# A change to a kernel

A Trainium2 kernel in raw Bass. Each change is traced through the code before it is run; then its result is given, and at the end why.

## The inputs

From the reference program:

~~~python
kernel_name = 'mk_prb_d1_jaxref_r4_3783dc'
_drawn_inputs = setup_inputs
def setup_inputs(seed: int=0):
    np.random.seed(seed)
    _w = jnp.asarray
    def _L0_attn_setup():
        import jax, jax.numpy as jnp
        import numpy as np
        DIM = 256
        H = 16
        HD = DIM // H
        BS = 64
        SPARSITY = 0.95
        SCALE = HD ** (-0.5)
        key = jax.random.key(seed)
        k1, k2, k3 = jax.random.split(key, 3)
        B, N = (2, 512)
        x = jax.random.normal(k1, (B, N, DIM), jnp.float32)
        qkv_w = jax.random.normal(k2, (3 * DIM, DIM), jnp.float32) * DIM ** (-0.5)
        proj_w = jax.random.normal(k3, (DIM, DIM), jnp.float32) * DIM ** (-0.5)
        proj_b = jnp.zeros((DIM,), jnp.float32)
        return {'x': x, 'qkv_w': qkv_w, 'proj_w': proj_w, 'proj_b': proj_b}
    _L0_attn_in = _L0_attn_setup()
    def _L0_ffn_setup():
        import jax, jax.numpy as jnp
        import numpy as np
        B, S, D = (2, 512, 256)
        E, K, F = (16, 2, 128)
        FS = 256
        key = jax.random.key(seed)
        ks = jax.random.split(key, 8)
        def w(k, shape, fan_in):
            return jax.random.normal(k, shape, jnp.float32) / np.sqrt(fan_in).astype(np.float32)
        return {'x': jax.random.normal(ks[0], (B, S, D), jnp.float32), 'Wr': w(ks[1], (D, E), D), 'Wg': w(ks[2], (E, D, F), D), 'Wu': w(ks[3], (E, D, F), D), 'Wd': w(ks[4], (E, F, D), F), 'Sg': w(ks[5], (D, FS), D), 'Su': w(ks[6], (D, FS), D), 'Sd': w(ks[7], (FS, D), FS)}
    _L0_ffn_in = _L0_ffn_setup()
    _d = {'L0_attn_x': _L0_attn_in['x'], 'L0_attn_qkv_w': _L0_attn_in['qkv_w'], 'L0_attn_proj_w': _L0_attn_in['proj_w'], 'L0_attn_proj_b': _L0_attn_in['proj_b'], 'L0_ffn_Wr': _L0_ffn_in['Wr'], 'L0_ffn_Wg': _L0_ffn_in['Wg'], 'L0_ffn_Wu': _L0_ffn_in['Wu'], 'L0_ffn_Wd': _L0_ffn_in['Wd'], 'L0_ffn_Sg': _L0_ffn_in['Sg'], 'L0_ffn_Su': _L0_ffn_in['Su'], 'L0_ffn_Sd': _L0_ffn_in['Sd']}
    _x0 = _d['L0_attn_x']
    _d['L0_attn_x'] = jax.random.normal(jax.random.fold_in(jax.random.key(seed), 1), (16, 512, 256), dtype=_x0.dtype)
    del _x0
    return _d
def setup_inputs(seed=0):
    import zlib
    import numpy as np
    out = dict(_drawn_inputs(seed))
    spreads = {'L0_attn_proj_b': (0.0, 0.1)}
    factors = {}
    for name, (base, spread) in spreads.items():
        noise = np.random.default_rng([zlib.crc32(name.encode()), seed]).standard_normal(out[name].shape)
        drawn = base * np.exp(spread * noise) if base else spread * noise
        out[name] = jnp.asarray(drawn.astype(out[name].dtype))
    for name, factor in factors.items():
        out[name] = (out[name] * factor).astype(out[name].dtype)
    return out
~~~

## The kernel

This version passes the check below. Parts that the changes do not touch are left out, as marked.

~~~python
from contextlib import ExitStack
import concourse.bass as bass
from concourse import mybir
ALU = mybir.AluOpType
ACT = mybir.ActivationFunctionType
AX = mybir.AxisListType.X
F32 = mybir.dt.float32
F32R = mybir.dt.float32r
I32 = mybir.dt.int32
P = 128
MASKED = -float(2 ** 100)
LN_EPS = 1e-5
class Order:
    def __init__(self, engine, sem, base=0):
        self.engine, self.sem, self.base, self.n = engine, sem, base, 0
# ... lines 16 to 20 left out
def f32(ap):
    return ap.bitcast(F32)
class Shapes:
    def __init__(self, x, qkv_wT, Wr, Wg, Sg):
        self.B, self.N, self.D = x.shape
        self.T = self.B * self.N
        self.KD = self.D // P
        self.TB = self.N // P
# ... lines 29 to 31 left out
        self.H, self.HD = 16, self.D // 16
        self.BS = 64
        self.M = self.N // self.BS
# ... lines 35 to 38 left out
def phase_route(nc, sh, dram, keep):
    B, N, D, KD, TB, NT, E = sh.B, sh.N, sh.D, sh.KD, sh.TB, sh.NT, sh.E
    ST, M = sh.SLOT_TILES, sh.M
    with ExitStack() as ctx:
        def sb(name, shape, dt=F32):
            return ctx.enter_context(nc.sbuf_tensor(name, shape, dt))
        def ps(name, shape=(P, 512)):
            return ctx.enter_context(nc.psum_tensor(name, list(shape), F32))
        def sem(name):
            return ctx.enter_context(nc.semaphore(name))
# ... lines 49 to 75 left out
        before = sb("before", [P, P])
# ... lines 77 to 85 left out
        exp_ready = sem("exp_ready")
# ... lines 87 to 109 left out
        def _(sp):
# ... lines 111 to 115 left out
            def step(b, i, load):
                ready, at, nxt = sp.snap(b + 1), sp.snap(b), sp.snap(b + 2)
# ... lines 118 to 129 left out
        def route_pairs(order):
# ... lines 131 to 152 left out
            v.tensor_tensor(r["pairs"][:].rearrange("p (e t) -> p t e", e=E), r["hot0"][:], r["hot1"][:],
                            ALU.add).then_inc(pairs_ready, 1)
# ... lines 155 to 169 left out
            do(v.scalar_tensor_tensor(out=r["base"][:], in0=r["begin"][:], scalar=float(P), in1=ahead[:, :, 0],
                                      op0=ALU.mult, op1=ALU.subtract))
# ... lines 172 to 181 left out
                do(v.tensor_reduce(r["slot"][:, j, :], r["cand"][:], AX, ALU.add))
            do(v.tensor_copy(keep["slot"][:], r["slot"][:]))
# ... lines 184 to 193 left out
            Q, G, W = ST // 2, sh.GATE_LAG, sh.DOWN_LAG
# ... lines 195 to 203 left out
        def _(pool):
# ... lines 205 to 220 left out
            nc.gpsimd.affine_select(out=keep["ident"][:], in_=keep["ident"][:], compare_op=ALU.not_equal, fill=1.0,
                                    base=0, pattern=[[-1, P]], channel_multiplier=1).then_inc(ident_made, 1)
            nc.gpsimd.affine_select(out=before[:], in_=before[:], compare_op=ALU.is_gt, fill=0.0,
                                    base=0, pattern=[[1, P]], channel_multiplier=-1).then_inc(ident_made, 1)
# ... lines 225 to 335 left out
                nc.tensor.matmul(ps_before[c][:], before[:], route["pairs"][:, cols], start=True, stop=True)
                last = nc.tensor.matmul(ps_all[c][:], ones[:], route["pairs"][:, cols], start=True, stop=True)
# ... lines 338 to 365 left out
def past(b, n):
    return not isinstance(b, int) or b >= n
# ... lines 368 to 381 left out
def phase_shared(nc, sh, dram, keep):
    B, N, D, KD, TB, NT, FS = sh.B, sh.N, sh.D, sh.KD, sh.TB, sh.NT, sh.FS
    M, BS, H, HD = sh.M, sh.BS, sh.H, sh.HD
    HG = P // HD
    KF = FS // P
    with ExitStack() as ctx:
        def sb(name, shape, dt=F32):
            return ctx.enter_context(nc.sbuf_tensor(name, shape, dt))
        def sem(name):
            return ctx.enter_context(nc.semaphore(name))
        def two(name, shape, dt=F32):
            return [sb(f"{name}{i}", shape, dt) for i in range(2)]
# ... lines 394 to 405 left out
        hh = [two(f"sh_hh{f}_", [P, N], F32R) for f in range(KF)]
        hl = [two(f"sh_hl{f}_", [P, N], F32R) for f in range(KF)]
        ps_gu = [[ctx.enter_context(nc.psum_tensor(f"sh_ps_gu{f}{g}", [P, N], F32)) for g in range(2)]
# ... lines 409 to 430 stand in the diff
        x_here = [sem(f"sh_x_here{i}") for i in range(2)]
# ... lines 432 to 449 left out
        def _(sp):
            for g, w in enumerate((dram["Sg"], dram["Su"])):
                sp.dma_start(w_in[:, :, g, :], w.rearrange("(k p) f -> p k f", p=P)).then_inc(w_here, 16)
            sp.dma_start(wd_in[:], dram["Sd"].rearrange("(k p) d -> p k d", p=P)).then_inc(w_here, 16)
            sp.dma_start(bias[:], dram["proj_b"].broadcast_to([P, D])).then_inc(w_here, 16)
            sp.dma_start(qkv_in[:], dram["qkv_wT"].rearrange("(k p) d -> p k d", p=P)[:, :, 0:2 * D]).then_inc(qkv_here, 16)
            for i in range(2):
                sp.dma_start(x_in[i][:], one(x_tok[i:i + 1])).then_inc(x_here[i], 16)
            def store_x(b, i):
                ready, at = (b + 1, b) if isinstance(b, int) else (sp.snap(b + 1), sp.snap(b))
                sp.wait_ge(xh_ready, ready)
                sp.wait_ge(xl_ready, ready)
# ... lines 462 to 472 stand in the diff
                sp.dma_start(one(part_tok[bass.ds(at, 1)]), part[i][:]).then_inc(part_stored[i], 16)
            def load(b, i):
                used, at = (b - 1, b) if isinstance(b, int) else (sp.snap(b - 1), sp.snap(b))
                sp.wait_ge(xb_ready, used)
                sp.dma_start(x_in[i][:], one(x_tok[bass.ds(at, 1)])).then_inc(x_here[i], 16)
# ... lines 478 to 482 left out
            with sp.Fori(2, B // 2) as h:
                for i in range(2):
# ... lines 485 to 512 stand in the diff
            def step(h, i):
                if past(h, 2):
                    pool.wait_ge(in_table[i], (h // 2 if isinstance(h, int) else h_half[0]) * (2 * G * 16))
                nc.gpsimd.tensor_copy(stage_place[i][:], keep["place"][:, :, bass.ds(h * G, G)]).then_inc(staged, 1)
                nc.gpsimd.tensor_copy(stage_token[i][:], keep["token"][:, bass.ds(h * G, G)]).then_inc(staged, 1)
# ... lines 518 to 532 left out
            for i in range(2):
                pool.wait_ge(in_table[i], (S // 2) * 2 * G * 16)
        @block.scalar
        def _(act):
            act.wait_ge(w_here, 64)
            nc.scalar.copy(w_part[0][:], w_in[:])
            nc.scalar.copy(wd_part[0][:], wd_in[:]).then_inc(w_high, 1)
            def high_x(b, i, before):
                if past(b, 2):
# ... lines 542 to 554 stand in the diff
                    act.wait_ge(gs_ready, KF * b - KF + f + 1)
                nc.scalar.activation(th[f][:], ps_gu[f][0][:], ACT.Tanh, scale=0.5).then_inc(tanh_ready, 1)
            def high_h(b, i, f):
# ... lines 558 to 560 left out
                nc.scalar.copy(hh[f][i][:], hid[f][:]).then_inc(hh_ready, 1)
            def step(b, hb, i):
                if not isinstance(b, int) or b < B - 1:
                    high_x(b + 1, 1 - i, hb + i)
                for f in range(KF):
# ... lines 566 to 573 stand in the diff
            with act.Fori(2, B // 2 - 1) as h:
                for i in range(2):
# ... lines 576 to 596 stand in the diff
                order = Order(dve, select_order)
                dve.wait_ge(c_in_psum, 1)
                order.done(nc.vector.tensor_reduce(c_top[:], ps_c[:], AX, ALU.max))
                order.wait()
                order.done(nc.vector.tensor_tensor(kept[:], ps_c[:], c_top[:].unsqueeze(2).broadcast_to([P, B, M]), ALU.is_ge))
# ... lines 602 to 608 stand in the diff
                    dve.wait_ge(gu_in_psum, KF * b - KF)
                    dve.wait_ge(x_stored[i], 32 * before)
                nc.vector.tensor_tensor(xl[i][:], keep["xT"][:, :, bass.ds(b * N, N)], f32(xh[i][:]),
                                        ALU.subtract).then_inc(xl_ready, 1)
            def hidden(b, f):
                dve.wait_ge(tanh_ready, KF * b + f + 1)
                nc.vector.scalar_tensor_tensor(out=gs[f][:], in0=th[f][:], scalar=1.0, in1=ps_gu[f][0][:],
                                               op0=ALU.add, op1=ALU.mult).then_inc(gs_ready, 1)
# ... lines 617 to 620 left out
                nc.vector.scalar_tensor_tensor(out=hid[f][:], in0=gs[f][:], scalar=0.5, in1=ps_gu[f][1][:],
                                               op0=ALU.mult, op1=ALU.mult).then_inc(hid_ready, 1)
# ... lines 623 to 625 left out
            def add_bias(b, hb, i):
                dve.wait_ge(x_here[i], 16 * hb + 16)
# ... lines 628 to 661 left out
        def _(pe):
# ... lines 663 to 669 left out
            def block_scores():
                pe.wait_ge(sums_ready, 1)
# ... lines 672 to 678 stand in the diff
            def gate_up(b, i):
# ... lines 680 to 708 left out
def phase_experts(nc, sh, dram, keep):
    D, KD, E, F, ST = sh.D, sh.KD, sh.E, sh.F, sh.SLOT_TILES
# ... lines 711 to 713 left out
    with ExitStack() as ctx:
        def sb(name, shape, dt=F32):
            return ctx.enter_context(nc.sbuf_tensor(f"ex_{name}", shape, dt))
        def ps(name, shape):
            return ctx.enter_context(nc.psum_tensor(f"ex_{name}", shape, F32))
        def sem(name):
            return ctx.enter_context(nc.semaphore(f"ex_{name}"))
# ... lines 721 to 757 left out
        def _(sp):
# ... lines 759 to 770 left out
            def step(p, i):
                i = i % 2
                at = p * (2 * P) if isinstance(p, int) else sp.snap(p * (2 * P))
                ready = p + 1 if isinstance(p, int) else sp.snap(p + 1)
# ... lines 775 to 795 left out
        def _(act):
# ... lines 797 to 824 left out
            half = [None]
# ... lines 826 to 874 left out
        def _(pe):
# ... lines 876 to 914 left out
            group = [None]
# ... lines 916 to 939 left out
def phase_attention(nc, sh, dram, keep):
    B, N, D, KD, TB, H, HD, M = sh.B, sh.N, sh.D, sh.KD, sh.TB, sh.H, sh.HD, sh.M
    G = 4
    Q = H // G
# ... lines 944 to 950 stand in the diff
    U = B * J
    WORK = ((1, "qk", 0), (2, "top", 0), (3, "qk", 1), (5, "o", 0), (7, "turn", 0), (9, "turn", 1), (10, "top", 1),
            (11, "qk", 2), (13, "o", 1), (15, "qk", 3), (17, "final", 0), (18, "top", 2), (19, "final", 1), (21, "o", 2),
            (23, "v", 0), (25, "v", 1), (26, "top", 3), (29, "o", 3))
    with ExitStack() as ctx:
        def sb(name, shape, dt=F32):
            return ctx.enter_context(nc.sbuf_tensor(f"at_{name}", shape, dt))
        def ps(name, shape):
            return ctx.enter_context(nc.psum_tensor(f"at_{name}", shape, F32))
        def sem(name):
            return ctx.enter_context(nc.semaphore(f"at_{name}"))
        ring = [ps(f"ring{i}", [P, 2, N]) for i in range(RING)]
        ps_pv = ps("ps_pv", [P, N])
        ps_work = ps("ps_work", [P, N])
        stack = [[sb(f"stack{s}{r}", [P, 4, N], F32R) for r in range(3)] for s in range(2)]
        pt = [sb(f"pt{t}", [P, G, N]) for t in range(TB)]
        w_part, wp_part = keep["qkv_part"], keep["proj_part"]
        vx = [sb(f"vx{i}", [P, TB, H, 2 * HD]) for i in range(3)]
        xh, xl = sb("xh", [P, KD, N], F32R), sb("xl", [P, KD, N], F32R)
# ... lines 970 to 976 stand in the diff
        on_raw = [sb(f"on_raw{c}", [P, N]) for c in range(KD)]
        on_part = [sb(f"on_part{x}", [P, KD, N], F32R) for x in range(2)]
        part = sb("part", [P, TB, D])
# ... lines 980 to 986 stand in the diff
            sem("qk_in_psum"), sem("raw_ready"), sem("split_high"), sem("split_ready"))
        qk_out = [sem(f"qk_out{g}") for g in range(KD)]
        stack_here = [sem(f"stack_here{g}") for g in range(KD)]
        s_in_psum, s_max = sem("s_in_psum"), sem("s_max")
        top_in_psum, top_high, top_low = sem("top_in_psum"), sem("top_high"), sem("top_low")
        top_here = [sem(f"top_here{i}") for i in range(2)]
        st_in_psum, exp_ready = sem("st_in_psum"), sem("exp_ready")
# ... lines 994 to 996 left out
        on_in_psum, turn_ready, on_high, on_low = sem("on_in_psum"), sem("turn_ready"), sem("on_high"), sem("on_low")
# ... lines 998 to 1003 stand in the diff
        one = lambda ap: ap.rearrange("o p t d -> (o p) t d")
# ... lines 1005 to 1017 left out
        def at(j, first, last):
# ... lines 1019 to 1023 left out
        def group(c, q):
            return (2 * c + q // 2) % 3
        @block.sync
        def _(sp):
            def val(x):
                return x if isinstance(x, int) else sp.snap(x)
            def load_x(b):
                here, used = val(b), val(2 * b)
                if past(b, 1):
                    sp.wait_ge(v_in_psum, used)
# ... lines 1034 to 1081 stand in the diff
                sp.dma_start(one(out_tok[bass.ds(here, 1)]), part[:]).then_inc(out_stored, 16)
            def load_part(b):
                here, stored = val(b), val(16 * b)
                if past(b, 1):
# ... lines 1086 to 1126 stand in the diff
        @block.gpsimd
# ... lines 1128 to 1133 stand in the diff
            for i in range(3):
                nc.gpsimd.memset(vx[i][:], 0.0).then_inc(ones_made, 1)
            pool.wait_ge(ones_made, 4)
# ... lines 1137 to 1149 stand in the diff
                                        ALU.subtract).then_inc(split_ready, 1)
            def split_on(b, c):
# ... lines 1152 to 1157 stand in the diff
                                        ALU.subtract).then_inc(on_low, 1)
            def gather_y(b):
                if past(b, 1):
                    pool.wait_ge(added, 4 * b)
                nc.gpsimd.tensor_copy(stage[:], keep["slot"][:, :, bass.ds(TB * b, TB)]).then_inc(staged, 1)
                pool.wait_ge(staged, 1)
# ... lines 1164 to 1169 stand in the diff
            def add_y(b):
                pool.wait_ge(y_here, 2 * TB * 16 * (b + 1))
                for j in range(2):
                    nc.gpsimd.tensor_tensor(
                        yg[j][:], yg[j][:],
                        keep["weight"][:, j, bass.ds(TB * b, TB)].unsqueeze(2).broadcast_to([P, TB, D]),
                        ALU.mult).then_inc(added, 1)
                pool.wait_ge(part_here, 16 * b + 16)
# ... lines 1178 to 1187 stand in the diff
                    split_on(b - 1, 0)
# ... lines 1189 to 1199 left out
        def _(act):
            def raw_qk(b, which):
                act.wait_ge(qk_in_psum, QK * b + which + 1)
                if past(b, 1) or which >= 2:
                    act.wait_ge(split_ready, QK * b + which - 1)
                nc.scalar.copy(qk_raw[which % 2][:], ps_work[:]).then_inc(raw_ready, 1)
            def take_v(b, c, o):
                act.wait_ge(v_in_psum, 2 * b + o + 1)
                nc.scalar.copy(vx[c][:, 2 * o:2 * o + 2, :, 0:HD],
                               ps_work[:].rearrange("p (t h d) -> p t h d", t=2, h=H)).then_inc(v_ready, 1)
            def raw_on(b, c):
# ... lines 1211 to 1213 left out
                nc.scalar.copy(on_raw[c][:], ps_work[:]).then_inc(turn_ready, 1)
            def take_pv(u):
# ... lines 1216 to 1218 left out
                nc.scalar.copy(o_unit[:], ps_pv[:]).then_inc(pv_ready, 1)
            def exp_pair(b, c, j):
                n, t, pair = J * b + j, j % HALF // 2, j % 2
                act.wait_ge(st_in_psum, n + 1)
                if pair == 0 and past(n, HALF):
# ... lines 1224 to 1230 stand in the diff
                take_v(0, 0, o)
            def body(b, c, first=False, last=False):
                for j in range(J):
# ... lines 1234 to 1249 left out
        def _(dve):
            v = nc.vector
            def max_pair(b, slot, m, u, k):
# ... lines 1253 to 1257 left out
                v.tensor_reduce(cols[:, :, TB * pair + t], slot[0][:], AX, ALU.max).then_inc(s_max, 1)
            def take_top(u, q, past_use):
                i = q % 2
# ... lines 1261 to 1269 stand in the diff
                dve.wait_ge(ot_in_psum, u + 1)
                o = ps_work[:].rearrange("p (t g c) -> p t g c", t=TB, g=G)
                if past(u, 1):
                    dve.wait_ge(on_ready, u)
                v.reciprocal(rec[:], o[:, :, :, HD]).then_inc(rec_ready, 1)
# ... lines 1275 to 1277 left out
                v.tensor_tensor(on[:, :, q * G * HD:(q + 1) * G * HD].rearrange("p t (g d) -> p t g d", g=G),
                                o[:, :, :, 0:HD], rec[:].unsqueeze(3).broadcast_to([P, TB, G, HD]),
                                ALU.mult).then_inc(on_ready, 1)
            def add_final(b, o):
                dve.wait_ge(added, 4 * (b + 1))
                dve.wait_ge(fin_in_psum, 2 * b + o + 1)
                rows = part[:, 2 * o:2 * o + 2, :].rearrange("p t d -> p (t d)")
                v.tensor_tensor(rows, ps_work[:], rows, ALU.add).then_inc(fin_ready, 1)
# ... lines 1286 to 1289 left out
            def body(b, c, first=False, last=False):
                for j in range(J):
                    q = j // HALF
                    if not (last and q >= 2):
                        max_pair(b, (s_slot(c, j), q % 2), J * b + j + 2 * HALF, Q * b + q + 2, j % HALF)
# ... lines 1295 to 1301 stand in the diff
                            take_o(b - 1, Q - 1)
# ... lines 1303 to 1309 left out
        def _(pe):
            def qk(b, which):
# ... lines 1312 to 1340 left out
            def top_by_query(u, q):
                pe.wait_ge(s_max, HALF * u + HALF)
                nc.tensor.transpose(ps_work[0:G * TB, 0:P], top[q % 2][:], keep["ident"][:]).then_inc(top_in_psum, 1)
# ... lines 1344 to 1348 left out
            def work_free(b, name, which):
                if name == "qk":
                    pe.wait_ge(raw_ready, QK * (b + 1) + which + 1)
                elif name == "v":
                    pe.wait_ge(v_ready, 2 * (b + 1) + which + 1)
                elif name == "top":
                    pe.wait_ge(top_low, Q * b + which + 2)
                elif name == "o":
                    pe.wait_ge(on_ready, Q * b + which)
# ... lines 1358 to 1360 left out
                    pe.wait_ge(fin_ready, 2 * b + (which - 1))
# ... lines 1362 to 1368 stand in the diff
                    last = nc.tensor.matmul(slot[:, half, :], stack[0][r][rows, pl, t * P:(t + 1) * P],
                                            stack[1][r][rows, pl, :], start=True, stop=True)
                last.then_inc(s_in_psum, 1)
# ... lines 1372 to 1378 stand in the diff
                    last = nc.tensor.matmul(slot[:, half, :], stack[1][r][rows, pl, t * P:(t + 1) * P],
                                            stack[0][r][rows, pl, :], start=True, stop=True)
                last.then_inc(st_in_psum, 1)
            def pv(b, c, q, t):
                u = Q * b + q
                pe.wait_ge(exp_ready, 2 * (TB * u + t + 1))
# ... lines 1385 to 1389 left out
                for g in range(G):
# ... lines 1391 to 1397 stand in the diff
                qk(0, which)
            for o in range(2):
                pe.wait_ge(*((v_ready, 1) if o else (raw_ready, QK)))
# ... lines 1401 to 1408 left out
            def body(b, c, first=False, last=False):
                for j in range(J):
                    q, n = j // HALF, J * b + j
                    ahead = not (last and q >= 2)
                    if isinstance(n, int) and n + 2 * HALF - 2 >= U:
                        pe.wait_ge(exp_ready, n - 2)
                    else:
                        pe.wait_ge(s_max, n + 2 * HALF - 1)
# ... lines 1417 to 1427 left out
                    for name, which in at(j, first, last):
                        earlier = [w for k, *w in WORK if present(*w, first, last)]
                        here = earlier.index([name, which])
# ... lines 1431 to 1450 left out
            pe.wait_ge(on_ready, Q * B - 1)
            o_by_token(Q * B - 1)
            for c in range(KD):
                pe.wait_ge(*((turn_ready, KD * (B - 1) + 1) if c else (on_ready, Q * B)))
# ... lines 1455 to 1458 left out
def build(nc, x, qkv_wT, proj_wT, proj_b, Wr, Wg, Wu, Wd, Sg, Su, Sd, out, phases=9):
    sh = Shapes(x, qkv_wT, Wr, Wg, Sg)
    dram = dict(x=x, qkv_wT=qkv_wT, proj_wT=proj_wT, proj_b=proj_b, Wr=Wr, Wg=Wg, Wu=Wu, Wd=Wd, Sg=Sg, Su=Su,
                Sd=Sd, out=out)
    def scratch(name, shape, dt=F32):
        dram[name] = nc.dram_tensor(f"scratch_{name}", list(shape), dt, kind="Internal").ap()
# ... lines 1465 to 1476 stand in the diff
        keep = dict(
            ident=sb("ident", [P, P]),
            slot=sb("slot", [P, 2, sh.NT], I32),
# ... lines 1480 to 1485 stand in the diff
            keep["xT"] = inner.enter_context(nc.sbuf_tensor("xT_all", [P, sh.KD, sh.T], F32))
            keep["xsum"] = inner.enter_context(nc.sbuf_tensor("xsum", [P, sh.KD, sh.B * sh.M], F32))
# ... lines 1488 to 1496 left out
def kernel(L0_attn_x, L0_attn_qkv_w, L0_attn_proj_w, L0_attn_proj_b, L0_ffn_Wr, L0_ffn_Wg, L0_ffn_Wu, L0_ffn_Wd,
           L0_ffn_Sg, L0_ffn_Su, L0_ffn_Sd):
# ... lines 1499 to 1505 stand in the diff
    nc = bacc.Bacc("TRN2", target_bir_lowering=False, num_devices=1)
    args = [nc.dram_tensor(n, a.shape, mybir.dt.from_np(a.dtype), kind="ExternalInput").ap()
# ... lines 1508 to 1511 left out
~~~

## The check

Each version is built for the chip and then run in the instruction-level simulator with its race detector on. The run must end, and the outputs must be finite and agree with the reference within bounds. A version can fail by a data race, a semaphore race, a deadlock, NaN or inf, wrong values, a read of memory that it has not written, or a refusal by the build. The simulator fills memory that was never written with NaN and refuses most reads of bytes that still belong to an earlier tile.

## Change 1, to the kernel above

~~~diff
--- before.py
+++ after.py
@@ -409,22 +409,20 @@
                  for f in range(KF)]
         ps_out = [ctx.enter_context(nc.psum_tensor(f"sh_ps_out{i}", [P, 2, D], F32)) for i in range(TB // 2)]
         qkv_in = sb("sh_qkv_in", [P, KD, 2 * D])
-        own_head = sb("sh_own_head", [P, HG])
+        own_all = sb("sh_own_all", [P, 2, 4, HD])
+        own_head = sb("sh_own_head", [P, 2, 4])
         eye_all = sb("sh_eye_all", [P, H, M])
         eye = sb("sh_eye", [P, M])
         k_sum = sb("sh_k_sum", [P, KD, B, M])
-        q_own = [sb(f"sh_q_own{g}", [P, B, HG, M]) for g in range(KD)]
+        q_own = [sb(f"sh_q_own{g}", [P, B, 2, M, 4]) for g in range(KD)]
         c_top = sb("sh_c_top", [P, B])
         kept = sb("sh_kept", [P, B, M])
         kept2 = sb("sh_kept2", [P, B, M])
-        mask = sb("sh_mask", [P, B, M])
-        wide = two("sh_wide", [P, M, BS])
         ps_sum = ctx.enter_context(nc.psum_tensor("sh_ps_sum", [P, 2, KD, B * M], F32))
         ps_c = ctx.enter_context(nc.psum_tensor("sh_ps_c", [P, B, M], F32))
         qkv_here, select_made, sums_in_psum = sem("sh_qkv_here"), sem("sh_select_made"), sem("sh_sums_in_psum")
+        own_made = sem("sh_own_made")
         sums_ready, c_in_psum, select_order = sem("sh_sums_ready"), sem("sh_c_in_psum"), sem("sh_select_order")
-        mask_ready, wide_ready = sem("sh_mask_ready"), sem("sh_wide_ready")
-        wide_stored = [sem(f"sh_wide_stored{i}") for i in range(2)]
         w_here = sem("sh_w_here")
         w_high = sem("sh_w_high")
         w_low = sem("sh_w_low")
@@ -462,11 +460,6 @@
                 for x, parts in enumerate((xh, xl)):
                     sp.dma_start(dram["xp"][bass.ds(at, 1), x].rearrange("o p k n -> (o p) k n"),
                                  f32(parts[i][:])).then_inc(x_stored[i], 16)
-            def store_wide(b, i):
-                ready, at = (b + 1, b) if isinstance(b, int) else (sp.snap(b + 1), sp.snap(b))
-                sp.wait_ge(wide_ready, ready)
-                sp.dma_start(dram["mask"][bass.ds(at, 1)].rearrange("o p n -> (o p) n"),
-                             wide[i][:].rearrange("p m c -> p (m c)")).then_inc(wide_stored[i], 16)
             def step(b, i):
                 ready, at = ((TB // 2) * (b + 1), b) if isinstance(b, int) else (sp.snap((b + 1) * (TB // 2)), sp.snap(b))
                 sp.wait_ge(part_ready, ready)
@@ -485,28 +478,22 @@
                     load(2 * h + i, i)
                     store_x(2 * h + i - 1, 1 - i)
                     step(2 * h + i - 2, i)
-                    store_wide(2 * h + i - 4, i)
             store_x(B - 1, 1)
             for b in range(B - 2, B):
                 step(b, b % 2)
-            for b in range(B - 4, B):
-                store_wide(b, b % 2)
             for i in range(2):
                 sp.wait_ge(part_stored[i], 16 * (B // 2))
                 sp.wait_ge(x_stored[i], 32 * (B // 2))
-                sp.wait_ge(wide_stored[i], 16 * (B // 2))
         @block.gpsimd
         def _(pool):
-            nc.gpsimd.memset(own_head[:], 1.0).then_inc(select_made, 1)
+            nc.gpsimd.memset(own_all[:], 1.0).then_inc(select_made, 1)
             nc.gpsimd.memset(eye_all[:], 1.0).then_inc(select_made, 1)
             pool.wait_ge(select_made, 2)
-            nc.gpsimd.affine_select(out=eye_all[:], in_=eye_all[:], compare_op=ALU.is_equal, fill=0.0, base=0,
-                                    pattern=[[-M, H], [-1, M]], channel_multiplier=1).then_inc(select_made, 1)
-            nc.gpsimd.affine_select(out=own_head[:], in_=own_head[:], compare_op=ALU.is_ge, fill=0.0, base=0,
-                                    pattern=[[-HD, HG]], channel_multiplier=1).then_inc(select_made, 1)
-            pool.wait_ge(select_made, 4)
-            nc.gpsimd.affine_select(out=own_head[:], in_=own_head[:], compare_op=ALU.is_gt, fill=0.0, base=HD,
-                                    pattern=[[HD, HG]], channel_multiplier=-1).then_inc(select_made, 1)
+            by_row = eye_all[:].rearrange("p (a r) m -> p a r m", r=4)
+            nc.gpsimd.affine_select(out=by_row, in_=by_row, compare_op=ALU.is_equal, fill=0.0, base=0,
+                                    pattern=[[-4 * M, H // 4], [-1, 4], [-4, M]], channel_multiplier=1).then_inc(select_made, 1)
+            nc.gpsimd.affine_select(out=own_all[:], in_=own_all[:], compare_op=ALU.is_equal, fill=0.0, base=0,
+                                    pattern=[[-4 * HD, 2], [-1, 4], [-4, HD]], channel_multiplier=1).then_inc(select_made, 1)
             G = 4
             stage_place = [sb(f"sh_stage_place{i}", [P, 2, G], I32) for i in range(2)]
             stage_token = [sb(f"sh_stage_token{i}", [P, G], I32) for i in range(2)]
@@ -542,13 +529,6 @@
                     act.wait_ge(gu_in_psum, KF * b - KF)
                     act.wait_ge(x_stored[i], 32 * before)
                 nc.scalar.copy(xh[i][:], keep["xT"][:, :, bass.ds(b * N, N)]).then_inc(xh_ready, 1)
-            def widen(b, hb, i):
-                if past(b, 2):
-                    act.wait_ge(wide_stored[i], 16 * hb)
-                else:
-                    act.wait_ge(mask_ready, 1)
-                nc.scalar.copy(wide[i][:], mask[:, bass.ds(b, 1), :].rearrange("p o m -> p (o m)").unsqueeze(2)
-                               .broadcast_to([P, M, BS])).then_inc(wide_ready, 1)
             def tanh(b, f):
                 act.wait_ge(gu_in_psum, KF * b + f + 1)
                 if past(b, 1):
@@ -566,8 +546,6 @@
                     tanh(b, f)
                 for f in range(KF):
                     high_h(b, i, f)
-                if past(b, 2):
-                    widen(b - 2, hb - 1, i)
             high_x(0, 0, 0)
             for b in range(4):
                 step(b, b // 2, b % 2)
@@ -576,21 +554,22 @@
                     step(2 * h + i, h, i)
             for b in range(B - 2, B):
                 step(b, b // 2, b % 2)
-            for b in range(B - 2, B):
-                widen(b, b // 2, b % 2)
         @block.vector
         def _(dve):
             dve.wait_ge(w_high, 1)
             nc.vector.tensor_tensor(w_part[1][:], w_in[:], f32(w_part[0][:]), ALU.subtract)
             nc.vector.tensor_tensor(wd_part[1][:], wd_in[:], f32(wd_part[0][:]), ALU.subtract).then_inc(w_low, 1)
             def block_means():
-                dve.wait_ge(select_made, 5)
+                dve.wait_ge(select_made, 4)
                 dve.wait_ge(sums_in_psum, 1)
                 nc.vector.tensor_copy(k_sum[:].rearrange("p k b m -> p k (b m)"), ps_sum[:, 1])
+                nc.vector.tensor_reduce(own_head[:], own_all[:], AX, ALU.max).then_inc(own_made, 1)
+                dve.wait_ge(own_made, 1)
                 for g in range(KD):
-                    last = nc.vector.tensor_tensor(
-                        q_own[g][:], ps_sum[:, 0, g].rearrange("p (b m) -> p b m", m=M).unsqueeze(2).broadcast_to([P, B, HG, M]),
-                        own_head[:].unsqueeze(1).unsqueeze(3).broadcast_to([P, B, HG, M]), ALU.mult)
+                    for e in range(2):
+                        last = nc.vector.tensor_tensor(
+                            q_own[g][:, :, e], ps_sum[:, 0, g].rearrange("p (b m) -> p b m", m=M).unsqueeze(3).broadcast_to([P, B, M, 4]),
+                            own_head[:, e].unsqueeze(1).unsqueeze(2).broadcast_to([P, B, M, 4]), ALU.mult)
                 last.then_inc(sums_ready, 1)
                 nc.vector.tensor_reduce(eye[:], eye_all[:].rearrange("p h m -> p m h"), AX, ALU.max)
             def select():
@@ -602,7 +581,7 @@
                 order.wait()
                 order.done(nc.vector.tensor_tensor(kept2[:], kept[:], eye[:].unsqueeze(1).broadcast_to([P, B, M]), ALU.max))
                 order.wait()
-                nc.vector.tensor_scalar(mask[:], kept2[:], -1.0, -MASKED, ALU.add, ALU.mult).then_inc(mask_ready, 1)
+                nc.vector.tensor_scalar(keep["mask"][:], kept2[:], -1.0, -MASKED, ALU.add, ALU.mult)
             def low_x(b, i, before):
                 dve.wait_ge(xh_ready, b + 1)
                 if past(b, 2):
@@ -672,7 +651,7 @@
                 for b in range(B):
                     for g in range(KD):
                         last = nc.tensor.matmul(ps_c[HG * M * g:HG * M * (g + 1), b, :],
-                                                q_own[g][:, b].rearrange("p h m -> p (h m)"), k_sum[:, g, b, :],
+                                                q_own[g][:, b].rearrange("p e m r -> p (e m r)"), k_sum[:, g, b, :],
                                                 start=True, stop=True)
                 last.then_inc(c_in_psum, 1)
             pe.wait_ge(w_low, 1)
@@ -944,7 +923,7 @@
     HALF = 2 * TB
     J = Q * HALF
     QK = 2 * KD
-    PAIRED, MASK0 = 2 * HD, 3 * HD
+    MASK0 = 3 * HD
     TOP0 = MASK0 + M
     ROWS = TOP0 + 2
     RING = 3
@@ -970,7 +949,7 @@
         qk_raw = [sb(f"qk_raw{s}", [P, N]) for s in range(2)]
         qk_part = [[sb(f"qk_part{s}{x}", [P, N], F32R) for x in range(2)] for s in range(2)]
         top = [sb(f"top{i}", [P, G * TB]) for i in range(2)]
-        top_part = [[sb(f"top_part{i}{x}", [G * TB, P], F32R) for x in range(2)] for i in range(2)]
+        top_part = [sb(f"top_part{i}", [G * TB, 2, P], F32R) for i in range(2)]
         o_unit = sb("o_unit", [P, N])
         rec = sb("rec", [P, TB, G])
         on = sb("on", [P, TB, D])
@@ -980,7 +959,9 @@
         yg = [sb(f"yg{j}", [P, TB, D]) for j in range(2)]
         stage = sb("stage", [P, 2, TB], I32)
         block_of = sb("block_of", [M, N])
-        minus = sb("minus", [2, N])
+        minus = sb("minus", [M, N])
+        zero = sb("zero", [M, N])
+        wide = sb("wide", [P, M, sh.BS])
         consts, ones_made, const_rows = sem("consts"), sem("ones_made"), sem("const_rows")
         x_here = sem("x_here")
         qk_in_psum, raw_ready, split_high, split_ready = (
@@ -998,6 +979,8 @@
         fin_in_psum, fin_ready = sem("fin_in_psum"), sem("fin_ready")
         staged, y_here, added = sem("staged"), sem("y_here"), sem("added")
         part_here, out_stored = sem("part_here"), sem("out_stored")
+        begun, widened = sem("begun"), sem("widened")
+        mask_out = [sem(f"mask_out{g}") for g in range(KD)]
         tokens = lambda t: t.rearrange("(b t p) d -> b p t d", p=P, t=TB)
         part_tok = tokens(dram["part"])
         out_tok = dram["out"].rearrange("b (t p) d -> b p t d", p=P)
@@ -1034,48 +1017,43 @@
                 for x, into in enumerate((xh, xl)):
                     sp.dma_start(f32(into[:]), dram["xp"][bass.ds(here, 1), x].rearrange("o p k n -> (o p) k n")
                                  ).then_inc(x_here, 16)
-            def store_qk(b, which):
+            def slot(s, r, x):
+                return dram["stack"][s, r].rearrange("(e z) r n -> e (z r) n", e=2)[:, 4 * HD * x:4 * HD * (x + 1)]
+            def store_qk(b, c, which):
                 g, s = which // 2, which % 2
-                here, ready = val(b), val(QK * b + which + 1)
+                ready = val(QK * b + which + 1)
                 sp.wait_ge(split_ready, ready)
+                r = (2 * c + g) % 3
                 high, low = (f32(qk_part[s][x][:]) for x in range(2))
-                paired = lambda x: dram["qk"][bass.ds(here, 1), s, g, :, x, :].rearrange("o p n -> (o p) n")
-                sp.dma_start(paired(0), high).then_inc(qk_out[g], 16)
-                if s == 0:
-                    sp.dma_start(paired(1), low).then_inc(qk_out[g], 16)
-                else:
-                    sp.dma_start(paired(1), high).then_inc(qk_out[g], 16)
-                    sp.dma_start(dram["k_low"][bass.ds(here, 1), g].rearrange("o p n -> (o p) n"),
-                                 low).then_inc(qk_out[g], 16)
+                for x, rows in enumerate((high, high, low) if s else (high, low, high)):
+                    sp.dma_start(slot(s, r, x), rows).then_inc(qk_out[g], 16)
+            def store_mask(b, c):
+                ready = val(b + 1)
+                sp.wait_ge(widened, ready)
+                for g in range(KD):
+                    loaded = val(32 * b if g else 32 * b - 32)
+                    if past(b, 2 - g):
+                        sp.wait_ge(stack_here[1 - g], loaded)
+                    for e in range(2):
+                        rows = dram["stack"][1, (2 * c + g) % 3, 64 * e + MASK0:64 * e + TOP0].rearrange("m r n -> (m r) n")
+                        sp.dma_start(rows, wide[64 * g + 32 * e:64 * g + 32 * e + 32].rearrange("p m c -> p (m c)")
+                                     ).then_inc(mask_out[g], 16)
             def load_stack(b, c, g):
-                here, out = val(b), val(80 * b + 80)
+                out, masks = val(96 * b + 96), val(32 * b + 32)
                 if g == 1 and past(b, 1):
                     sp.wait_ge(st_in_psum, val(J * b - J // 2))
+                sp.wait_ge(mask_out[g], masks)
+                sp.wait_ge(qk_out[g], out)
                 r = (2 * c + g) % 3
-                for half in range(2):
-                    lo = 64 * half
-                    heads = dram["mask"][bass.ds(here, 1)].rearrange("o (r e m) n -> (o e) m r n", e=2, m=M)
-                    sp.dma_start(f32(stack[1][r][lo + MASK0:lo + TOP0, :, :]),
-                                 heads[half, :, 4 * g:4 * g + 4, :]).then_inc(stack_here[g], 16)
-                sp.wait_ge(qk_out[g], out)
-                for half in range(2):
-                    lo = 64 * half
-                    for s in range(2):
-                        both = dram["qk"][bass.ds(here, 1), s, g].rearrange("o (r e d) x n -> (o e) (d x) r n", e=2, d=HD)
-                        sp.dma_start(f32(stack[s][r][lo:lo + PAIRED, :, :]), both[half]).then_inc(stack_here[g], 16)
-                    third = dram["qk"][bass.ds(here, 1), 0, g, :, 0, :].rearrange("o (r e d) n -> (o e) d r n", e=2, d=HD)
-                    sp.dma_start(f32(stack[0][r][lo + PAIRED:lo + MASK0, :, :]), third[half]).then_inc(stack_here[g], 16)
-                    third = dram["k_low"][bass.ds(here, 1), g].rearrange("o (r e d) n -> (o e) d r n", e=2, d=HD)
-                    sp.dma_start(f32(stack[1][r][lo + PAIRED:lo + MASK0, :, :]), third[half]).then_inc(stack_here[g], 16)
+                for s in range(2):
+                    sp.dma_start(f32(stack[s][r][:]), dram["stack"][s, r]).then_inc(stack_here[g], 16)
             def top_rows(b, c, q):
                 ready = val(Q * b + q + 1)
                 sp.wait_ge(top_low, ready)
                 pairs = slice((q % 2) * 2, (q % 2) * 2 + 2)
-                for half in range(2):
-                    for x in range(2):
-                        row = 64 * half + TOP0 + x
-                        sp.dma_start(f32(stack[0][group(c, q)][row:row + 1, pairs, :]).rearrange("o r n -> o (r n)"),
-                                     f32(top_part[q % 2][x][half * HALF:(half + 1) * HALF, :])).then_inc(top_here[q % 2], 16)
+                for x in range(2):
+                    sp.dma_start(f32(stack[0][group(c, q)][TOP0 + x::64, pairs, :]).rearrange("e r n -> e (r n)"),
+                                 f32(top_part[q % 2][:, x, :])).then_inc(top_here[q % 2], 16)
             def store_out(b):
                 here, ready = val(b), val(2 * b + 2)
                 sp.wait_ge(fin_ready, ready)
@@ -1086,41 +1064,43 @@
                     sp.wait_ge(out_stored, stored)
                 sp.dma_start(part[:], one(part_tok[bass.ds(here, 1)])).then_inc(part_here, 16)
             load_x(0)
-            sp.wait_ge(consts, 4)
+            sp.wait_ge(consts, 5)
             for r in range(3):
-                for half in range(2):
-                    lo = 64 * half
-                    sp.dma_start(f32(stack[0][r][lo + MASK0:lo + TOP0, :, :]),
-                                 block_of[:].unsqueeze(1).broadcast_to([M, 4, N])).then_inc(const_rows, 16)
-                    sp.dma_start(f32(stack[1][r][lo + TOP0:lo + ROWS, :, :]),
-                                 minus[:].unsqueeze(1).broadcast_to([2, 4, N])).then_inc(const_rows, 16)
+                for e in range(2):
+                    for s, row, what in ((0, MASK0, block_of), (0, TOP0, zero), (1, TOP0, minus)):
+                        sp.dma_start(dram["stack"][s, r, 64 * e + row:64 * e + row + M],
+                                     what[:].unsqueeze(1).broadcast_to([M, 4, N])).then_inc(const_rows, 16)
+            store_mask(0, 0)
+            sp.wait_ge(const_rows, 16 * 18)
             for which in range(QK):
-                store_qk(0, which)
+                store_qk(0, 0, which)
                 if which % 2:
                     load_stack(0, 0, which // 2)
             load_part(0)
             top_rows(0, 0, 0)
             load_x(1)
             def body(b, c, first=False, last=False):
+                d = (c + 1) % 3
                 top_rows(b, c, 1)
                 if not last:
-                    store_qk(b + 1, 0)
-                    store_qk(b + 1, 1)
-                    load_stack(b + 1, (c + 1) % 3, 0)
+                    store_mask(b + 1, d)
+                    store_qk(b + 1, d, 0)
+                    store_qk(b + 1, d, 1)
+                    load_stack(b + 1, d, 0)
                 top_rows(b, c, 2)
                 if not last:
-                    store_qk(b + 1, 2)
-                    store_qk(b + 1, 3)
+                    store_qk(b + 1, d, 2)
+                    store_qk(b + 1, d, 3)
                 top_rows(b, c, 3)
                 if not last:
-                    load_stack(b + 1, (c + 1) % 3, 1)
+                    load_stack(b + 1, d, 1)
                 if not first:
                     store_out(b - 1)
                     load_part(b)
                 if not isinstance(b, int) or b + 2 < B:
                     load_x(b + 2)
                 if not last:
-                    top_rows(b + 1, (c + 1) % 3, 0)
+                    top_rows(b + 1, d, 0)
             batches(sp, body)
             store_out(B - 1)
             sp.wait_ge(out_stored, 16 * B)
@@ -1128,6 +1108,7 @@
         def _(pool):
             nc.gpsimd.memset(block_of[:], 1.0).then_inc(ones_made, 1)
             nc.gpsimd.memset(minus[:], -1.0).then_inc(consts, 1)
+            nc.gpsimd.memset(zero[:], 0.0).then_inc(consts, 1)
             pool.wait_ge(ones_made, 1)
             nc.gpsimd.affine_select(out=block_of[:], in_=block_of[:], compare_op=ALU.is_equal, fill=0.0, base=0,
                                     pattern=[[1, M], [0, sh.BS]], channel_multiplier=-1).then_inc(consts, 1)
@@ -1137,13 +1118,21 @@
             for i in range(3):
                 last = nc.gpsimd.memset(vx[i][:, :, :, HD:HD + 1], 1.0)
             last.then_inc(consts, 2)
+            def widen(b):
+                if past(b, 1):
+                    for g in range(KD):
+                        pool.wait_ge(mask_out[g], 32 * b)
+                    pool.sem_inc(begun, 1)
+                nc.gpsimd.tensor_copy(wide[:], keep["mask"][:, bass.ds(b, 1), :].rearrange("p o m -> p (o m)").unsqueeze(2)
+                                      .broadcast_to([P, M, sh.BS])).then_inc(widened, 1)
             def split(b, which):
                 s = which % 2
                 pool.wait_ge(raw_ready, QK * b + which + 1)
                 if which >= 2:
-                    pool.wait_ge(qk_out[0], 80 * b + 80)
+                    pool.wait_ge(qk_out[0], 96 * b + 96)
                 elif past(b, 1):
-                    pool.wait_ge(qk_out[1], 80 * b)
+                    pool.wait_ge(qk_out[1], 96 * b)
+                pool.sem_inc(begun, 1)
                 nc.gpsimd.tensor_copy(qk_part[s][0][:], qk_raw[s][:]).then_inc(split_high, 1)
                 pool.wait_ge(split_high, QK * b + which + 1)
                 nc.gpsimd.tensor_tensor(qk_part[s][1][:], qk_raw[s][:], f32(qk_part[s][0][:]),
@@ -1152,6 +1141,7 @@
                 pool.wait_ge(turn_ready, KD * b + c + 1)
                 if past(b, 1):
                     pool.wait_ge(fin_in_psum, 2 * b)
+                pool.sem_inc(begun, 1)
                 nc.gpsimd.tensor_copy(on_part[0][:, c, :], on_raw[c][:]).then_inc(on_high, 1)
                 pool.wait_ge(on_high, KD * b + c + 1)
                 nc.gpsimd.tensor_tensor(on_part[1][:, c, :], on_raw[c][:], f32(on_part[0][:, c, :]),
@@ -1164,6 +1154,8 @@
                 pool.sem_clear(staged)
                 for j in range(2):
                     for t in range(TB):
+                        pool.wait_ge(exp_ready, J * b + J // 2 + 2 * (TB * j + t))
+                        pool.sem_inc(begun, 1)
                         nc.gpsimd.indirect_dma_start(
                             out=yg[j][:, t, :], out_offset=None, in_=dram["y"],
                             in_offset=bass.IndirectOffsetOnAxis(ap=stage[:, j, t:t + 1], axis=0)).then_inc(y_here, 16)
@@ -1178,10 +1170,12 @@
                 for j in range(2):
                     pool.wait_ge(added, 4 * b + 2 + j)
                     nc.gpsimd.tensor_tensor(part[:], part[:], yg[j][:], ALU.add).then_inc(added, 1)
+            widen(0)
             for which in range(QK):
                 split(0, which)
             def body(b, c, first=False, last=False):
                 if not last:
+                    widen(b + 1)
                     split(b + 1, 0)
                     split(b + 1, 1)
                 if not first:
@@ -1224,7 +1218,7 @@
                     act.wait_ge(pv_in_psum, (J // 2) * b + j // 2 - TB + 1)
                 nc.scalar.activation(pt[t][:, 2 * pair:2 * pair + 2, :], st_slot(c, j)[:], ACT.Exp,
                                      scale=float(HD) ** -0.5).then_inc(exp_ready, 1)
-            act.wait_ge(consts, 4)
+            act.wait_ge(consts, 5)
             for which in range(QK):
                 raw_qk(0, which)
             for o in range(2):
@@ -1261,9 +1255,9 @@
                 dve.wait_ge(top_in_psum, u + 1)
                 if past_use is not None:
                     dve.wait_ge(top_here[i], past_use)
-                v.tensor_copy(top_part[i][0][:], ps_work[0:G * TB, 0:P]).then_inc(top_high, 1)
+                v.tensor_copy(top_part[i][:, 0, :], ps_work[0:G * TB, 0:P]).then_inc(top_high, 1)
                 dve.wait_ge(top_high, u + 1)
-                v.tensor_tensor(top_part[i][1][:], ps_work[0:G * TB, 0:P], f32(top_part[i][0][:]),
+                v.tensor_tensor(top_part[i][:, 1, :], ps_work[0:G * TB, 0:P], f32(top_part[i][:, 0, :]),
                                 ALU.subtract).then_inc(top_low, 1)
             def take_o(b, q):
                 u = Q * b + q
@@ -1295,7 +1289,7 @@
                     for name, which in at(j, first, last):
                         if name == "top":
                             uses = 2 * b + (which + 1) // 2
-                            take_top(Q * b + which + 1, (which + 1) % Q, 64 * uses if past(b, 1) or which >= 1 else None)
+                            take_top(Q * b + which + 1, (which + 1) % Q, 32 * uses if past(b, 1) or which >= 1 else None)
                         elif name == "o" and which:
                             take_o(b, which - 1)
                         elif name == "o":
@@ -1362,7 +1356,7 @@
             def s_pair(slot, b, c, q, k):
                 t, pair = k // 2, k % 2
                 if k == 0 and q % 2 == 0:
-                    pe.wait_ge(stack_here[q // 2], 160 * b + 160)
+                    pe.wait_ge(stack_here[q // 2], 32 * b + 32)
                 r, pl = group(c, q), (q % 2) * 2 + pair
                 for half in range(2):
                     rows = slice(64 * half, 64 * half + TOP0)
@@ -1372,7 +1366,7 @@
             def st_pair(slot, b, c, j):
                 q, t, pair = j // HALF, j % HALF // 2, j % 2
                 if j % HALF == 0:
-                    pe.wait_ge(top_here[q % 2], 128 * b + 64 * (q // 2) + 64)
+                    pe.wait_ge(top_here[q % 2], 64 * b + 32 * (q // 2) + 32)
                 r, pl = group(c, q), (q % 2) * 2 + pair
                 for half in range(2):
                     rows = slice(64 * half, 64 * half + ROWS)
@@ -1391,7 +1385,6 @@
                     last = nc.tensor.matmul(ps_pv[2 * HD * g:2 * HD * (g + 1), :], vx[c][:, t, G * q + g, :],
                                             pt[t][:, g, :], start=(t == 0), stop=(t == TB - 1))
                 last.then_inc(pv_in_psum, 1)
-            pe.wait_ge(const_rows, 16 * 12)
             for which in range(QK):
                 if which:
                     pe.wait_ge(raw_ready, which)
@@ -1465,12 +1458,10 @@
     slots = sh.SLOT_TILES * P
     scratch("xn", [sh.T, sh.D])
     scratch("xp", [sh.B, 2, P, sh.KD, sh.N])
-    scratch("mask", [sh.B, P, sh.N])
     scratch("part", [sh.T, sh.D])
     scratch("table", [slots, 1], I32)
     scratch("y", [slots, sh.D])
-    scratch("qk", [sh.B, 2, sh.KD, P, 2, sh.N])
-    scratch("k_low", [sh.B, sh.KD, P, sh.N])
+    scratch("stack", [2, 3, P, 4, sh.N])
     with ExitStack() as ctx:
         def sb(name, shape, dt=F32):
             return ctx.enter_context(nc.sbuf_tensor(name, shape, dt))
@@ -1480,6 +1471,7 @@
             place=sb("place", [P, 2, sh.NT], I32),
             token=sb("token", [P, sh.NT], I32),
             weight=sb("weight", [P, 2, sh.NT]),
+            mask=sb("mask", [P, sh.B, sh.M]),
             experts=sb("experts", [1, sh.SLOT_TILES // 2 + sh.DOWN_LAG], I32),
         )
         with ExitStack() as inner:
@@ -1499,7 +1491,11 @@
     import numpy as np
     import concourse.bacc as bacc
     from concourse.bass_utils import run_bass_kernel_spmd
-    arrays = dict(x=L0_attn_x, qkv_wT=np.asarray(L0_attn_qkv_w).T, proj_wT=np.asarray(L0_attn_proj_w).T,
+    def by_half(w):
+        three, half, d = w.shape[0] // 3, 2, w.shape[1]
+        rows = w[:2 * three].reshape(-1, 4, half, 16, d).transpose(0, 2, 3, 1, 4).reshape(2 * three, d)
+        return np.concatenate([rows, w[2 * three:]])
+    arrays = dict(x=L0_attn_x, qkv_wT=by_half(np.asarray(L0_attn_qkv_w)).T, proj_wT=np.asarray(L0_attn_proj_w).T,
                   proj_b=np.asarray(L0_attn_proj_b).reshape(1, -1), Wr=L0_ffn_Wr, Wg=L0_ffn_Wg, Wu=L0_ffn_Wu,
                   Wd=L0_ffn_Wd, Sg=L0_ffn_Sg, Su=L0_ffn_Su, Sd=L0_ffn_Sd)
     arrays = {f"in_{n}": np.ascontiguousarray(a) for n, a in arrays.items()}
~~~

### Trace

1. Hunks in order.
- Shared buffers: `own_all` is added, `own_head` becomes [P,2,4], `q_own` [P,B,2,M,4]; `mask`, `wide` and their semaphores go; `own_made` is added.
- SP, ACT: `store_wide` and `widen` go.
- Pool: new `affine_select` patterns.
- DVE: `own_head` by reduction; the result goes to `keep["mask"]`.
- PE: columns (e m r).
- Attention buffers: `top_part` merged; `minus` [M,N]; `zero`, `wide`, `begun`, `widened`, `mask_out` added.
- SP: DRAM `stack` [2,3,P,4,N] replaces `qk`, `k_low` and `mask`; counts 96, 32, 32.
- Pool: `widen`, `sem_inc(begun)`, and `exp_ready` waits before the gathers.
- ACT, DVE, PE: counts; the PE wait on `const_rows` goes.
- Host: `by_half` permutes the q and k rows.

2. Layout. Old row order within 128 is (r,e,d). `by_half` reshapes 512 rows as (4 groups, 4, 2, 16) and transposes to (group, e, d, r), so partition = 64e+4d+r. `slot` views stack rows as e, (z r), and block x starts at 4*16*x = 64x, which is row z = 16x+d. The source order e,d,r matches. s=0 holds high, low, high and s=1 holds high, high, low: products hh, lh, hl over rows 0 to 47. The v rows are untouched. Values agree.

3. Does block selection follow the permutation? `own_all` keeps p = 64a+r+4d; the max over d gives 1 exactly for (e,r). `q_own` columns (e m r) put `ps_c` at partition 64g+32e+4m+r. `eye_all` keeps p = 32a+r+4m, so `eye` is one where p%32 is 4m+r. Both use the same order. `store_mask` takes `wide[64g+32e:+32]` into rows (m r) of half e. Matches head (g,r,e) in the stack.

4. Setup order. Two memsets and two selects give `select_made` 4; Pool waits 2 between and DVE waits 4. `own_head` is reduced with `own_made` and a DVE wait before its use, which the VectorE read-after-write warning calls for. Operand shapes are [P,B,M,4] on both sides with only one PSUM input. `sums_ready` rides the last in-order write.

5. `keep["mask"]` has no increment. Who orders it before attention? Later DVE work in this phase increments semaphores, and the whole expert phase stands between; how a block closes is builder code not printed. Its old consumer, ACT `widen` waiting on `mask_ready`, is removed too. Nothing printed still names it.

6. Constants. `consts`: minus 1, zero 1, block_of 1, vx 2, total 5; SP and ACT wait 5. `const_rows`: 3*2*3 = 18 DMAs, waited at 16*18. Rows 48-55 and 56-63 for s=0, and 56-63 for s=1, are written; masks fill 48-55 for s=1; qk fills 0-47. So all 64 rows per half exist before `load_stack` reads 128 rows. `store_mask(0,0)` runs beside the constant writes on disjoint rows. PE no longer waits for constants, but `stack_here` follows SP's wait.

7. DRAM slot reuse, with c = 0,1,2: b=0 uses slots 0,1; b=1 uses 2,0; b=2 uses 1,2; b=3 uses 0,1. Slot of (b,g0) was last read by (b-2,g1), and (b,g1) by (b-1,g0). `loaded` for g=0 is 32b-32 on `stack_here[1]`, which is batch b-2's total; for g=1 it is 32b on `stack_here[0]`, batch b-1's total. b=1, g=0 touches fresh slot 2 and rightly skips. The `store_qk` calls follow these waits on SP. At b=15 the values are 448 and 480. Correct.

8. Can increments of two loads mix? Load (b,g0) is issued after `store_mask(b)` waited `stack_here[0]` at 32b, so the earlier one has landed. Load (b,g1) waits `st_in_psum` 32b-16; that needs PE to have passed batch b-1's q=2 `stack_here[1]` wait, since S runs 16 pairs ahead. `mask_out` gains 32 per batch per g, and `widen` waits both before the next. `qk_out` gains 2*3*16 = 96; splits wait 96b+96 or 96b. No mixing.

9. SBUF reuse: the load now overwrites top rows 56 and 57. Load (b+1,g1) replaces (b,g0): it waits st of q0 and q1, before which PE waited `top_here`, so those writes have landed. Load (b+1,g0) replaces (b-1,g1): it follows `top_rows(b,c,1)`, whose transpose stands at j=2 of body b, behind all st of batch b-1. New top rows come only after `top_low`, hence after S and `stack_here`. S reads only to row 56, clear of the writes.

10. `top_rows`: `TOP0 + x::64` is rows 56+x and 120+x; two partitions of 1024 values against 16 partitions of 128, order (half,pair,t,p), 2048 each. The partition step is in dim 0, as the Trainium skill's page on DMA requires. Two DMAs give 32 per use; PE waits 64b+32(q//2)+32 and DVE 32*uses. Consistent.

11. `begun` only increments and nothing printed waits on it. `wide` reuse waits both `mask_out` semaphores at 32b before Pool writes.

12. Does the gather wait close a cycle? It asks for up to `exp_ready` 32b+30. Exp for j≥24 needs `top_rows(b,c,3)`, which SP issues after `store_qk(b+1,d,2)` and `(…,3)`, which need Pool's splits 2 and 3. If `gather_y(b)` stood before those splits, the run would hang. Body lines 1189 to 1199 are left out, so the order is unseen. `gather_y` waits `added` 4b, placing it after `add_y(b-1)`; splits 2 and 3 become ready at j=11 and 15, the second just after exp of j=15 meets the first gather threshold of 16, and waits starting at J//2 fit a gather placed last. Then the next body's `widen` and split start about when their inputs arrive. Printed lines show no cycle.

13. Space: attention grows by `zero` 2 KiB, `wide` 2 KiB and `mask` 512 B. The printed attention tiles total about 168 KB, with weight parts about 16 KB and small keeps, under the 208 KiB usable. Shared shrinks.

14. Weighing: layouts, counts and reuse close. The riskiest new access is the full-slot `load_stack` over top rows, closed by `sp.wait_ge(st_in_psum, ...)` for g=1 and by the `top_low` wait for g=0. The remaining risk is a deadlock through the unseen Pool order in step 12. The forecast is a pass.

Verdict before the run: it passes the check (chance of passing: 79 in 100).

### Result

The version passed the check. It also gave the right result on a Trainium2 chip.

## Why change 1 passed

A near version failed with a semaphore race:

~~~text
SemaphoreRace: SP (I-3240) waits for semaphore $220 at_mask_out >= 32, which can be met by SP (I-3226) (incremented it to 16), SP (I-3227) (incremented it to 32) and also by SP (I-3228) (incremented it to 48), SP (I-3229) (incremented it to 64): on hardware the wait may pass after either.
~~~

From that version to this one:

~~~diff
--- before.py
+++ after.py
@@ -980,5 +980,6 @@
         staged, y_here, added = sem("staged"), sem("y_here"), sem("added")
         part_here, out_stored = sem("part_here"), sem("out_stored")
-        begun, widened, mask_out = sem("begun"), sem("widened"), sem("mask_out")
+        begun, widened = sem("begun"), sem("widened")
+        mask_out = [sem(f"mask_out{g}") for g in range(KD)]
         tokens = lambda t: t.rearrange("(b t p) d -> b p t d", p=P, t=TB)
         part_tok = tokens(dram["part"])
@@ -1037,10 +1038,10 @@
                         rows = dram["stack"][1, (2 * c + g) % 3, 64 * e + MASK0:64 * e + TOP0].rearrange("m r n -> (m r) n")
                         sp.dma_start(rows, wide[64 * g + 32 * e:64 * g + 32 * e + 32].rearrange("p m c -> p (m c)")
-                                     ).then_inc(mask_out, 16)
+                                     ).then_inc(mask_out[g], 16)
             def load_stack(b, c, g):
-                out, masks = val(96 * b + 96), val(64 * b + 32 * g + 32)
+                out, masks = val(96 * b + 96), val(32 * b + 32)
                 if g == 1 and past(b, 1):
                     sp.wait_ge(st_in_psum, val(J * b - J // 2))
-                sp.wait_ge(mask_out, masks)
+                sp.wait_ge(mask_out[g], masks)
                 sp.wait_ge(qk_out[g], out)
                 r = (2 * c + g) % 3
@@ -1120,5 +1121,6 @@
             def widen(b):
                 if past(b, 1):
-                    pool.wait_ge(mask_out, 64 * b)
+                    for g in range(KD):
+                        pool.wait_ge(mask_out[g], 32 * b)
                     pool.sem_inc(begun, 1)
                 nc.gpsimd.tensor_copy(wide[:], keep["mask"][:, bass.ds(b, 1), :].rearrange("p o m -> p (o m)").unsqueeze(2)
~~~

The easiest place to break is the semaphore that tells `load_stack` its mask rows are in DRAM. `store_mask` issues four DMAs a batch, two per `g`, and they may finish in any order: the skill page on DMA says each SDMA engine posts its own +1, so only the full count from the DMAs meant proves landing.

The near version put all four on one `mask_out`, and `load_stack(0, 0, 0)` waited for 32 of 64. The message names that wait, I-3240: I-3226 and I-3227 can meet it, but so can I-3228 and I-3229, likely the `g` = 1 pair. The load could then read `dram["stack"]` before its own mask rows landed.

Here `.then_inc(mask_out[g], 16)` gives each `g` its own count, and `sp.wait_ge(mask_out[g], masks)` with 32b+32 is the full total of what has been issued on it. The next batch cannot add early: `widen` waits for both semaphores at 32b before it increments `widened`, and `store_mask` waits for `widened`. The rule is the message's: no other increments may meet a wait.

The stack slots are guarded by `stack_here[1 - g]` before a mask store, and by 96b+96 on `qk_out[g]` before a load. For `g` = 0 the mask store waits for 32b-32 although load (b-1, 1) has already been issued on `stack_here[1]`; this is safe because that load was held by `st_in_psum` until the earlier ones had landed.

The trace in hindsight. The forecast was right. Step 8 decided it: "`mask_out` gains 32 per batch per g, and `widen` waits both before the next" is the split that the near version lacked. Step 14 ranked the load over the top rows as riskiest instead; that is also closed, but it is not where the near version broke.



Step 12 rested on the left-out Pool body order and inferred that the gather stands last; the result settles that no deadlock follows, not the order itself. Step 5 left the phase-to-phase ordering of `keep["mask"]` to unseen builder code; the run reported no race there. Step 13 used a total with small buffers unseen; the build found space.

To carry over. When several DMAs in flight feed waits for different subsets, check that each wait asks for the full total on its semaphore up to the last DMA it means, and that any later increments are held until that total has been reached.
